# A change to a kernel

A Trainium2 kernel in Tile. Each change is traced through the code before it is run; then its result is given, and at the end why.

## The inputs

From the reference program:

~~~python
kernel_name = 'mk_hybrid_d2_jaxref_r8_bc2f41'
~~~

The reference program's inputs, by name, type and shape:

~~~text
L0_attn_a_x: float32 [4, 512, 128]
L0_attn_a_Wq: float32 [128, 128]
L0_attn_a_Wk: float32 [128, 128]
L0_attn_a_Wv: float32 [128, 128]
L0_attn_a_Wo: float32 [128, 128]
L0_attn_b_Wq: float32 [128, 128]
L0_attn_b_Wk: float32 [128, 128]
L0_attn_b_Wv: float32 [128, 128]
L0_attn_b_Wo: float32 [128, 128]
L0_attn_b_bo: float32 [128]
L0_attn_b_proj: float32 [16, 32, 8]
L0_ffn_gate_w: float32 [8, 128]
L0_ffn_w1: float32 [8, 128, 128]
L0_ffn_b1: float32 [8, 128]
L0_ffn_w2: float32 [8, 128, 128]
L0_ffn_b2: float32 [8, 128]
L0_ffn_w3: float32 [8, 128, 128]
L0_ffn_b3: float32 [8, 128]
L0_ffn_sw1: float32 [256, 128]
L0_ffn_sw2: float32 [256, 128]
L0_ffn_sw3: float32 [128, 256]
L1_attn_a_Wq: float32 [128, 512]
L1_attn_a_Wk: float32 [128, 512]
L1_attn_a_Wv: float32 [128, 512]
L1_attn_a_Wa: float32 [128, 512]
L1_attn_a_ba: float32 [512]
L1_attn_a_Wo: float32 [512, 128]
L1_attn_a_gamma: float32 [128]
L1_attn_a_beta: float32 [128]
L1_attn_b_wq: float32 [128, 128]
L1_attn_b_wk: float32 [128, 128]
L1_attn_b_wv: float32 [128, 128]
L1_attn_b_wo: float32 [128, 128]
L1_attn_b_gn_w: float32 [128]
L1_attn_b_gn_b: float32 [128]
L1_ffn_w_gate: float32 [352, 128]
L1_ffn_w_up: float32 [352, 128]
L1_ffn_w_down: float32 [128, 352]
~~~

## The kernel

This version passes the check below. Parts that the changes do not touch are left out, as marked.

~~~python
from contextlib import ExitStack, contextmanager
import numpy as np
import concourse.bass as bass
import concourse.tile as tile
from concourse import mybir
F32 = mybir.dt.float32
BF16 = mybir.dt.np(mybir.dt.bfloat16)
U32 = mybir.dt.uint32
AF = mybir.ActivationFunctionType
ALU = mybir.AluOpType
AX = mybir.AxisListType
P = 128
B, T = 4, 512
NT = B * T // P
J = T // P
H, DH = 16, 8
NG, HG = 4, 4
M = 32
E = 8
NH, DI = 8, 64
FF, NF, BLK = 352, 3, 16
def _constants():
# ... lines 23 to 33 left out
    c["first"] = np.tile(np.arange(E, 0, -1, dtype=f), (P, 1))
    c["two"] = (r[:, None] // DI == np.arange(2)[None, :]).astype(f)
    lev = np.zeros((P, 6, 64), f)
    for l in range(6):
        right = r[(r >> l) & 1 == 1]
        lev[:, l, :] = ((r[:, None] >> (l + 1)) == (right[None, :] >> (l + 1))) & ((r[:, None] >> l) & 1 == 0)
    c["lev"] = lev.reshape(P, -1)
    lo, hi = f(np.log(1.0 - 0.999)), f(np.log(1.0 - 0.9))
    gam = (f(1.0) - np.exp(np.linspace(lo, hi, H, dtype=f)).astype(f)).astype(np.float64)
    dist = r[None, :] - r[:, None]
    dec = np.where(dist[:, None, :] >= 0, gam[None, :, None] ** np.maximum(dist, 0)[:, None, :], 0.0)
# ... lines 45 to 55 left out
def _heads32(w):
    out = np.zeros(w.shape[:-1] + (H, 32), w.dtype)
    out[..., :DH] = w.reshape(w.shape[:-1] + (H, DH))
    return out.reshape(w.shape[:-1] + (H * 32,))
def _rows32(w):
    t = _heads32(w.T).T.reshape(NG, P, w.shape[1])
    return t.transpose(1, 0, 2).reshape(P, -1)
def _chunks(w):
    return w.reshape(-1, P, w.shape[1]).transpose(1, 0, 2).reshape(P, -1)
def _pad_rows(w, n):
    out = np.zeros((n, w.shape[1]), w.dtype)
    out[:w.shape[0]] = w
    return out
def _arrange(**a):
# ... lines 70 to 78 left out
    o["bo"] = np.tile(a["L0_attn_b_bo"], J)[None, :]
# ... lines 80 to 93 left out
    return {k: np.ascontiguousarray(v) for k, v in o.items()}
def _bc(ap, n):
    return ap.unsqueeze(len(ap.shape)).to_broadcast(list(ap.shape) + [n])
def _over(ap, n):
    return ap.unsqueeze(1).to_broadcast([ap.shape[0], n] + list(ap.shape[1:]))
class Net:
    def __init__(self, ctx, tc, d):
        self.tc, self.nc, self.d = tc, tc.nc, d
        nc = self.nc
        self.acts = ctx.enter_context(tc.tile_pool(name="acts", bufs=1))
        self.stat = ctx.enter_context(tc.tile_pool(name="stat", bufs=2))
        self.psum = None
        self.X = self.acts.tile([P, NT, P], F32, tag="X", name="X")
# ... lines 107 to 112 left out
        self.eps = self.acts.tile([P, 1], F32, tag="eps", name="eps")
        nc.vector.memset(self.eps, 1e-5)
        self.ones = self.acts.tile([1, P], F32, tag="ones", name="ones")
        nc.vector.memset(self.ones, 1.0)
        self.ident = self.k["ident"]
        self.quantized = None
    @contextmanager
    def banks(self, single, pairs):
        pool = lambda name, bufs: self.tc.tile_pool(name=name, bufs=bufs, space=bass.MemoryType.PSUM)
        with ExitStack() as ctx:
            self.psum = ctx.enter_context(pool("psum", single))
            self.pairs = ctx.enter_context(pool("pairs", pairs)) if pairs else None
            yield
    def load(self, pool, names):
        for name in names:
            src = self.d[name]
            self.k[name] = pool.tile(list(src.shape), src.dtype, tag=name, name=self.nm(name))
            self.nc.sync.dma_start(self.k[name], src)
    def nm(self, s):
        self.n += 1
        return f"{s}_{self.n}"
    def bank(self, shape=(P, T)):
        return self.psum.tile(list(shape), F32, tag="bank", name=self.nm("bank"))
    def new(self, pool, shape, tag, **kw):
        return pool.tile(list(shape), F32, tag=tag, name=self.nm(tag), **kw)
    def xb(self, b):
        return self.X[:, b * J:(b + 1) * J, :]
    def rstd(self, var, tag):
        nc = self.nc
        r = self.new(self.stat, var.shape, tag)
        nc.scalar.activation(r, var, AF.Sqrt, bias=self.eps)
        nc.vector.reciprocal(r, r)
        return r
    def norm(self, src):
        nc = self.nc
        mv = self.new(self.stat, [P, NT, 2], "mv")
        for i in range(NT):
            st = self.new(self.stat, [P, 6], "bn", bufs=4)
            nc.vector.bn_stats(st, src(i))
            nc.vector.bn_aggr(mv[:, i, :], st)
        r = self.rstd(mv[:, :, 1], "rstd")
        def make(pool, b, tag):
            xn = self.new(pool, [P, J, P], tag)
            for j in range(J):
                i = b * J + j
                nc.vector.tensor_scalar(xn[:, j, :], src(i), mv[:, i, 0:1], r[:, i:i + 1], ALU.subtract, ALU.mult)
            return xn
        return make
    def transposed(self, pool, xn, tag, scale=None, bias=None):
        nc = self.nc
        out = self.new(pool, [P, T], tag)
        ps = self.bank()
        for j in range(J):
            nc.tensor.transpose(ps[:, j * P:(j + 1) * P], xn[:, j, :], self.ident)
        if scale is None:
            nc.scalar.copy(out, ps)
        else:
            nc.scalar.activation(out, ps, AF.Identity, scale=scale, bias=bias)
        return out
    def xi(self, i):
        return self.X[:, i, :]
    def mm(self, out, lhsT, rhs, start=True, stop=True):
        self.nc.tensor.matmul(out, lhsT=lhsT, rhs=rhs, start=start, stop=stop)
    def add_x(self, b, ps):
        self.nc.vector.tensor_tensor(self.xb(b), self.xb(b), ps.rearrange("p (j d) -> p j d", d=P), ALU.add)
    def attention(self):
        nc, k = self.nc, self.k
        wa = k["wa"]
        wq, wk, wv, wo = (wa[:, i * P:(i + 1) * P] for i in range(4))
        scale = float(np.float32(1.0) / np.sqrt(np.float32(DH)))
        by_query = (((0, 0), (1, P)), ((2, 0),), ((3, 0),))
        by_key = (((0, 0),), ((1, 0), (3, 3 * P)), ((2, 0),))
        ALL = range(HG)
        with ExitStack() as ctx:
            tp = lambda name, bufs: ctx.enter_context(self.tc.tile_pool(name="a_" + name, bufs=bufs))
            big, mid, pt = tp("big", 1), tp("mid", 2), tp("pt", 3)
            pair = lambda: self.pairs.tile([P, 2, T], F32, tag="pair", name=self.nm("pair"))
# ... lines 190 to 200 left out
            ots = {}
            def prepare(b):
                xs = self.transposed(mid, norm(mid, b, "xn"), "xnT")
                for w, pads, t in ((wq, qs, "qc"), (wk, ks, "kc")):
                    ps = self.bank()
                    self.mm(ps, w, xs)
                    c = self.new(mid, [P, T], t)
                    nc.scalar.copy(c, ps)
                    for h in range(H):
                        nc.sync.dma_start(pads[b % 2][32 * (h % HG):32 * (h % HG) + DH, h // HG, :], c[h * DH:(h + 1) * DH, :])
                ps = self.bank()
                for j in range(J):
                    self.mm(ps[:, j * P:(j + 1) * P], xs[:, j * P:(j + 1) * P], wv)
                nc.scalar.copy(vs[b % 2][:, :, :, :DH], ps.rearrange("p (j h d) -> p j h d", j=J, d=DH))
                ots[b] = self.new(mid, [P, NG, T], "ot")
# ... lines 216 to 232 left out
            def shifted(g):
                b, G = divmod(g, NG)
                ps = self.bank()
                for c in range(J):
                    nc.tensor.transpose(ps[:, c * P:(c + 1) * P], tops[g % 2][:, c, :], self.ident)
                qm = self.new(mid, [P, T], "qm")
                nc.vector.tensor_tensor(qm, qs[b % 2][:, G, :], ps, ALU.subtract)
                return qm
            def weigh(g, qm, step):
# ... lines 242 to 251 left out
                for h in range(2):
                    w = pt.tile([P, 2, T], F32, tag=f"w{h}", name=self.nm(f"w{h}"))
# ... lines 254 to 259 left out
                return ws
            def values(g, po, ws, step):
                b, G = divmod(g, NG)
                for c, o in step:
                    for i in ALL:
                        r = slice(32 * i, 32 * i + 32)
                        self.mm(po[r, c * P:], vs[b % 2][:, c, 4 * G + i, :], ws[i // 2][:, i % 2, o:o + T - c * P],
                                start=(c == 0), stop=(step is by_key[-1]))
            def project(b):
                ot = ots.pop(b)
                mg = self.new(mid, [P, J, P], "mg")
                for half in range(2):
                    ps = pair()
                    for jj in range(2):
                        j = 2 * half + jj
                        for G in range(NG):
                            nc.tensor.transpose(ps[:, jj, G * P:(G + 1) * P], ot[:, G, j * P:(j + 1) * P], self.ident)
                    num = ps.rearrange("p j (h r) -> p j h r", r=32)
                    den = self.new(mid, [P, 2, H], "den")
                    nc.vector.tensor_scalar(den, num[:, :, :, DH], 1e-12, None, ALU.max)
                    nc.vector.reciprocal(den, den)
                    nc.vector.tensor_tensor(mg[:, 2 * half:2 * half + 2, :].rearrange("p j (h d) -> p j h d", d=DH),
                                            num[:, :, :, :DH], _bc(den, DH), ALU.mult)
                mT = self.transposed(mid, mg, "mT")
                ps = self.bank()
                for j in range(J):
                    self.mm(ps[:, j * P:(j + 1) * P], mT[:, j * P:(j + 1) * P], wo)
                self.add_x(b, ps)
# ... lines 288 to 314 left out
    def experts(self):
        nc, k = self.nc, self.k
        we, ws = k["we"], k["ws"]
# ... lines 318 to 320 left out
        with ExitStack() as ctx:
            tp = lambda name, bufs: ctx.enter_context(self.tc.tile_pool(name="e_" + name, bufs=bufs))
# ... lines 323 to 342 left out
            def pick(out, x):
                red(m, x, ALU.max)
                tt(out, x, _bc(m, E), ALU.is_equal)
                tt(out, out, first, ALU.mult)
                red(m, out, ALU.max)
                tt(out, out, _bc(m, E), ALU.is_equal)
# ... lines 349 to 356 left out
            for b in range(B):
# ... lines 358 to 378 left out
                waiting = []
                def into_y(src, rhs, begin=False, end=False):
                    for j in range(J):
                        self.mm(py[:, j * P:(j + 1) * P], src[:, j * P:(j + 1) * P], rhs,
                                start=(begin and j == 0), stop=(end and j == J - 1))
                def second(e, h, x3):
                    ps = self.bank()
                    self.mm(ps, w2[:, e * P:(e + 1) * P], h)
                    y = self.new(sm, [P, T], "y")
                    nc.vector.scalar_tensor_tensor(y, ps, b2[:, e:e + 1], x3, ALU.add, ALU.mult)
                    waiting.append((y, self.ident))
                ahead = None
                begun = False
                for e in range(E):
# ... lines 393 to 404 left out
                    if len(waiting) > 1:
                        into_y(*waiting.pop(0), begin=not begun)
                        begun = True
                second(*ahead)
                for c in range(2):
# ... lines 410 to 415 left out
                    nc.vector.tensor_tensor(y, h, p2, ALU.mult)
                    into_y(*waiting.pop(0))
                    waiting.append((y, sw3[:, c * P:(c + 1) * P]))
                while waiting:
                    into_y(*waiting.pop(0), end=not waiting)
                self.add_x(b, py)
    def favor(self):
        nc, k = self.nc, self.k
        wb = k["wb"]
        wq, wk, wv, wo = (wb[:, i * P:(i + 1) * P] for i in range(4))
        pb = wb[:, 4 * P:]
        A = DH + 1
        scale, rm, eps = 1.0 / float(np.sqrt(DH)), 1.0 / float(np.sqrt(M)), 1e-6
        with ExitStack() as ctx:
            tp = lambda name, bufs: ctx.enter_context(self.tc.tile_pool(name="f_" + name, bufs=bufs))
            mid, sm = tp("mid", 2), tp("sm", 3)
            norm = self.norm(self.xi)
            def features(xs, w, tag):
                ps = self.bank()
                self.mm(ps, w, xs)
# ... lines 436 to 454 left out
            for b in range(B):
# ... lines 456 to 465 left out
                W = HG * A
# ... lines 467 to 500 left out
    def gated(self):
        nc, k = self.nc, self.k
        wg = k["wg"]
        wq, wk, wv, wa, wo = (wg[:, i * T:(i + 1) * T] for i in range(5))
        gs = k["gs"]
        lev = k["lev"].bitcast(U32)
        with ExitStack() as ctx:
            tp = lambda name, bufs: ctx.enter_context(self.tc.tile_pool(name="g_" + name, bufs=bufs))
            big, mid, qf, sm = tp("big", 1), tp("mid", 2), tp("qf", 6), tp("sm", 4)
            norm = self.norm(self.xi)
            res = [norm(big, b, f"res{b}") for b in range(B)]
            norm = self.norm(lambda i: res[i // J][:, i % J, :])
            def prepare(b):
                xs = self.transposed(mid, norm(mid, b, "xn"), "xnT", scale=gs[:, NG:NG + 1], bias=gs[:, NG + 1:NG + 2])
                pairs = []
                pd = self.bank([P, J * NG * 4])
                dd = pd.rearrange("p (j q x) -> p j q x", q=NG, x=4)
                for p in range(NG):
                    c = slice(p * P, (p + 1) * P)
                    pq, pk, pa = self.bank(), self.bank(), self.bank()
                    self.mm(pa, wa[:, c], xs)
                    self.mm(pk, wk[:, c], xs)
                    self.mm(pq, wq[:, c], xs)
                    Q, K, A = (self.new(qf, [P, T], n) for n in ("Q", "K", "A"))
                    nc.scalar.activation(A, pa, AF.Sigmoid, bias=gs[:, p:p + 1])
                    nc.scalar.copy(K, pk)
                    kk, qk = self.new(mid, [P, T], "kk"), self.new(mid, [P, T], "qk")
                    nc.scalar.activation(kk, pk, AF.Square)
                    nc.vector.tensor_tensor(qk, pq, K, ALU.mult)
                    nc.vector.tensor_tensor(Q, pq, A, ALU.mult)
                    for j in range(J):
                        t = slice(j * P, (j + 1) * P)
                        self.mm(dd[:, j, p, 0:2], qk[:, t], k["two"])
                        self.mm(dd[:, j, p, 2:4], kk[:, t], k["two"])
                    pairs.append((Q, K, A))
                dg = self.new(mid, [P, J, NG, 2], "dg")
                nc.scalar.copy(dg, dd[:, :, :, 0:2])
                rn = self.new(mid, [P, J, NG, 2], "rn")
                nc.vector.tensor_scalar(rn, dd[:, :, :, 2:4], 1e-24, None, ALU.max)
                nc.scalar.activation(rn, rn, AF.Sqrt)
                nc.vector.reciprocal(rn, rn)
                V = self.new(mid, [P, J, T], "V")
                for j in range(J):
                    ps = self.bank()
                    self.mm(ps, xs[:, j * P:(j + 1) * P], wv)
                    nc.vector.tensor_tensor(V[:, j, :].rearrange("p (h d) -> p h d", d=DI),
                                            ps.rearrange("p (h d) -> p h d", d=DI),
                                            _bc(rn[:, j].rearrange("p q x -> p (q x)"), DI), ALU.mult)
                return pairs, dg, V
            def halves(t, l):
                v = t.rearrange("p (n two w) -> p n two w", two=2, w=1 << l)
                return v[:, :, 0, :], v[:, :, 1, :]
            def attend(b, two, pairs, dg, V, ot):
                heads = [(p, hh) for p in two for hh in range(2)]
                rows = [slice(0, DI), slice(DI, P)]
                W, tot, banks = {}, {}, {}
                for p, hh in heads:
                    w = self.new(sm, [P, J, P], "w", bufs=8)
                    nc.gpsimd.tensor_tensor(w, _over(self.ident, J), _bc(dg[:, :, p, hh], P), ALU.mult)
                    W[p, hh] = [w]
                for p in two:
                    tot[p] = pairs[p][2]
                for l in range(9):
                    for p in two:
                        Q, K, _ = pairs[p]
                        for hh in range(2):
                            r = rows[hh]
                            w = W[p, hh][0]
                            if l < 6:
                                if l % 2 == 0:
                                    banks[p, hh] = self.bank([P, 2, J, 64])
                                ps = banks[p, hh]
                                for c in range(J):
                                    t = slice(c * P, (c + 1) * P)
                                    self.mm(ps[:, l % 2, c, :], K[r, t], halves(Q[r, t], l)[1])
                                out = halves(w.rearrange("p c t -> p (c t)"), l)[1]
                                nb, wd = P >> (l + 1), 1 << l
                                mask = _over(lev[:, l * 64:(l + 1) * 64], J)
                                nc.vector.copy_predicated(
                                    w.rearrange("p c (n two w) -> p c n two w", two=2, w=wd)[:, :, :, 1, :],
                                    mask.rearrange("p c (n w) -> p c n w", w=wd),
                                    ps[:, l % 2].rearrange("p c (n w) -> p c n w", w=wd))
                            elif l == 6:
                                ps = self.bank([DI, J, DI])
                                for c in range(J):
                                    self.mm(ps[:, c, :], K[r, c * P:c * P + DI], Q[r, c * P + DI:(c + 1) * P])
                                nc.scalar.copy(w[:DI, :, DI:], ps)
                            else:
                                n = P if l == 7 else 2 * P
                                ps = self.bank([P, 2, n])
                                for i in range(2):
                                    ks, qs = (2 * i * P, (2 * i + 1) * P) if l == 7 else (i * P, 2 * P)
                                    self.mm(ps[:, i, :], K[r, ks:ks + P], Q[r, qs:qs + n])
                                o = self.new(sm, [P, 2, n], f"w{l}")
                                nc.scalar.copy(o, ps)
                                W[p, hh].append(o)
                        if l < 8:
                            n, wd = T >> (l + 1), 1 << l
                            tl, tr = halves(tot[p], 0)
                            tl, tr = tl.rearrange("p n w -> p (n w)"), tr.rearrange("p n w -> p (n w)")
                            qr, kl = halves(Q, l)[1], halves(K, l)[0]
                            nc.vector.tensor_tensor(qr, qr, _bc(tl, wd), ALU.mult)
                            nc.gpsimd.tensor_tensor(kl, kl, _bc(tr, wd), ALU.mult)
                            if l < 7:
                                t = self.new(sm, [P, n], f"t{l}", bufs=2)
                                nc.gpsimd.tensor_tensor(t, tl, tr, ALU.mult)
                                tot[p] = t
                for p in two:
                    po = self.bank()
                    for hh in range(2):
                        w, w7, w8 = W[p, hh]
                        h = 2 * p + hh
                        v = lambda c: V[:, c, h * DI:(h + 1) * DI]
                        o = po[rows[hh], :]
                        for c in range(J):
                            self.mm(o[:, c * P:(c + 1) * P], v(c), w[:, c, :], start=(c == 0), stop=False)
                        for i in range(2):
                            self.mm(o[:, (2 * i + 1) * P:(2 * i + 2) * P], v(2 * i), w7[:, i, :], start=False, stop=False)
                        for i in range(2):
                            self.mm(o[:, 2 * P:], v(i), w8[:, i, :], start=False, stop=(i == 1))
                    nc.scalar.copy(ot[:, p, :], po)
            ready = prepare(0)
            for b in range(B):
                nc.gpsimd.tensor_tensor(self.xb(b), self.xb(b), res[b], ALU.add)
                ot = self.new(big, [P, NG, T], "ot")
                attend(b, (0, 1), *ready, ot)
                attend(b, (2, 3), *ready, ot)
                ready = prepare(b + 1) if b + 1 < B else None
                ps = self.bank()
                for j in range(J):
                    for p in range(NG):
                        self.mm(ps[:, j * P:(j + 1) * P], ot[:, p, j * P:(j + 1) * P], wo[:, p * P:(p + 1) * P],
                                start=(p == 0), stop=(p == NG - 1))
                self.add_x(b, ps)
    def fp4(self, pool, dst, src):
        nc = self.nc
        n = src.shape[1]
        nb = n // BLK
        blk = lambda t: t.rearrange("p (n k) -> p n k", k=BLK)
        ts, stt = nc.vector.tensor_scalar, nc.vector.scalar_tensor_tensor
        sc, rc = self.new(pool, [P, nb], f"sc{n}"), self.new(pool, [P, nb], f"rc{n}")
        nc.vector.tensor_reduce(sc, blk(src), AX.X, ALU.max, apply_absolute_value=True)
        ts(sc, sc, 1.0 / 6.0, 1e-12, ALU.mult, ALU.max)
        nc.vector.reciprocal(rc, sc)
        ts(sc, sc, 0.5, None, ALU.mult)
        z, a, s, u = (self.new(pool, [P, n], f"{t}{n}") for t in "zasu")
        nc.gpsimd.tensor_tensor(blk(z), blk(src), _bc(rc, BLK), ALU.mult)
        nc.scalar.activation(a, z, AF.Abs)
        ts(s, a, 0.25, None, ALU.is_gt)
        ts(u, a, 5.0, 2.0, ALU.is_gt, ALU.mult)
        stt(s, a, 0.75, s, ALU.is_gt, ALU.add)
        stt(u, a, 3.5, u, ALU.is_gt, ALU.add)
        stt(s, a, 1.25, s, ALU.is_gt, ALU.add)
        stt(u, a, 2.5, u, ALU.is_gt, ALU.add)
        stt(s, a, 1.75, s, ALU.is_gt, ALU.add)
        stt(s, u, 2.0, s, ALU.mult, ALU.add)
        stt(s.bitcast(U32), z.bitcast(U32), 0x80000000, s.bitcast(U32), ALU.bitwise_and, ALU.bitwise_or)
        nc.gpsimd.tensor_tensor(blk(dst), blk(s), _bc(sc, BLK), ALU.mult)
    def quantized_weights(self):
# ... lines 660 to 662 left out
        wT = self.acts.tile([P, 2 * FF], F32, tag="fwT", name="fwT")
        dT = self.acts.tile([P, NF * P], F32, tag="fdT", name="fdT")
        with self.tc.tile_pool(name="qw", bufs=1) as pool:
# ... lines 666 to 684 left out
    def fp4_ffn(self):
        nc = self.nc
        wT, dT = self.quantized_weights()
        with ExitStack() as ctx:
            tp = lambda name, bufs: ctx.enter_context(self.tc.tile_pool(name="q_" + name, bufs=bufs))
# ... lines 690 to 733 left out
    def retention(self):
        nc, k = self.nc, self.k
        wr = k["wr"]
        wq, wk = wr[:, :P], wr[:, P:2 * P]
        o = 2 * P
        wqp, wkp, wvp, wo = (wr[:, o + i * T:o + (i + 1) * T] for i in range(4))
        gw, gb = (wr[:, o + 4 * T + i * NG:o + 4 * T + (i + 1) * NG] for i in range(2))
        dec = k["dec"].rearrange("p (h t) -> p h t", t=P)
        with ExitStack() as ctx:
            tp = lambda name, bufs: ctx.enter_context(self.tc.tile_pool(name="r_" + name, bufs=bufs))
# ... lines 744 to 746 left out
            def states(b):
                xnT[b] = xs = self.transposed(mid, norm(mid, b, "xn"), "xnT")
                ps = self.bank()
                self.mm(ps, wq, xs)
                qd = self.new(mid, [P, T], "qd")
                nc.vector.tensor_tensor(qd, ps, k["qdec"], ALU.mult)
                v = self.new(mid, [P, J, T], "v")
                pk = self.bank([P, J, P])
                for j in range(J):
                    t = slice(j * P, (j + 1) * P)
                    self.mm(pk[:, j, :], xs[:, t], wk)
                    ps = self.bank()
                    self.mm(ps, xs[:, t], wvp)
                    nc.scalar.copy(v[:, j, :], ps)
                kd = self.new(mid, [P, J, P], "kd")
                nc.vector.tensor_tensor(kd, pk, _over(k["kdec"], J), ALU.mult)
                S = [None]
                for c in range(J - 1):
                    ps = self.bank()
                    self.mm(ps, kd[:, c, :], v[:, c, :])
                    s = self.new(mid, [P, T], f"S{c}")
                    nc.vector.tensor_tensor(s, ps, k["same"], ALU.mult)
                    if c:
                        nc.vector.scalar_tensor_tensor(s, S[c], k["cdec"], s, ALU.mult, ALU.add)
                    S.append(s)
                return qd, v, S
            def weigh(b, G):
# ... lines 774 to 789 left out
                return ws
            def values(G, ws, qd, v, S, y):
                po = self.bank()
                for c in range(J):
                    t = slice(c * P, (c + 1) * P)
                    if c:
                        self.mm(po[:, t], S[c][:, G * P:(G + 1) * P], qd[:, t], stop=False)
                    for i in range(HG):
                        h = 4 * G + i
                        self.mm(po[32 * i:32 * i + 32, t], v[:, c, 32 * h:32 * h + 32], ws[i][:, c, :], start=(c == 0))
                nc.scalar.copy(y[:, G, :], po)
# ... lines 801 to 843 left out
    def store(self, out):
        ov = out.rearrange("(n p) d -> p n d", p=P)
        for b in range(B):
            self.nc.sync.dma_start(ov[:, b * J:(b + 1) * J, :], self.xb(b))
LAYERS = (
    (("attention", "experts", "favor", "experts"),
     ("wa", "kone", "identb", "lateb", "ws", "first", "we", "b3", "wb", "mhalf", "own", "bo")),
    (("gated", "fp4_ffn", "retention", "fp4_ffn"),
     ("gs", "wg", "two", "lev", "wf", "wr", "qdec", "kdec", "same", "cdec", "dec", "avg")),
)
BANKS = {"attention": (2, 3)}
def program(tc, d, out, layers=LAYERS):
    with ExitStack() as ctx:
        net = Net(ctx, tc, d)
        for i, (stages, names) in enumerate(layers):
            with tc.tile_pool(name=f"layer{i}", bufs=1, reuse_waits="tile") as pool:
                net.load(pool, names)
                for s in stages:
                    with net.banks(*BANKS.get(s, (8, 0))):
                        getattr(net, s)()
        net.store(out)
def kernel(**inputs):
# ... lines 866 to 869 left out
    for name, a in {**_arrange(**inputs), **_constants()}.items():
        arrays[f"in_{name}_dram"] = a
        d[name] = nc.dram_tensor(f"in_{name}_dram", a.shape, mybir.dt.from_np(a.dtype), kind="ExternalInput").ap()
    out = nc.dram_tensor("out_0_dram", (B * T, P), F32, kind="ExternalOutput").ap()
# ... lines 874 to 878 left out
~~~

## The check

Each version is built for the chip and then run in the instruction-level simulator with its race detector on. The run must end, and the outputs must be finite and agree with the reference within bounds. A version can fail by a data race, a semaphore race, a deadlock, NaN or inf, wrong values, a read of memory that it has not written, or a refusal by the build. The simulator fills memory that was never written with NaN and refuses most reads of bytes that still belong to an earlier tile. Tile gives a tile its slot at its first write; tiles of one tag take their slots in the order in which the code first writes them, while other ready work may be reordered; a deadlock over slots is found when the kernel is built. The race detector takes semaphore waits and drains, with what follows from them, as order. Queue order serves between TensorE's matmuls and transposes, except in the row-tile case below; on another engine it does not order a compute instruction's write after an earlier compute instruction's read, whatever the distance. It also counts as data races, when nothing orders them, two engines on one PSUM bank and 32-partition quadrant, reads included; two matmuls from different row tiles of one tiling mode into one bank and quadrant; and two Pool instructions in which different Q7 cores both read or both write the same 16 partitions, the cores being counted from each operand's start partition. A wait on an engine's compute instruction covers its earlier compute instructions. Most reads of SBUF or PSUM bytes last written under another tensor's name are refused, padding included.

## Change 1, to the kernel above

~~~diff
--- before.py
+++ after.py
@@ -38,6 +38,7 @@
         right = r[(r >> l) & 1 == 1]
         lev[:, l, :] = ((r[:, None] >> (l + 1)) == (right[None, :] >> (l + 1))) & ((r[:, None] >> l) & 1 == 0)
     c["lev"] = lev.reshape(P, -1)
+    c["tri"] = r[:, None] <= r[None, :]
     lo, hi = f(np.log(1.0 - 0.999)), f(np.log(1.0 - 0.9))
     gam = (f(1.0) - np.exp(np.linspace(lo, hi, H, dtype=f)).astype(f)).astype(np.float64)
     dist = r[None, :] - r[:, None]
@@ -114,6 +115,8 @@
         nc.vector.memset(self.eps, 1e-5)
         self.ones = self.acts.tile([1, P], F32, tag="ones", name="ones")
         nc.vector.memset(self.ones, 1.0)
+        self.onesp = self.acts.tile([P, 1], F32, tag="onesp", name="onesp")
+        nc.vector.memset(self.onesp, 1.0)
         self.ident = self.k["ident"]
         self.quantized = None
     @contextmanager
@@ -500,138 +503,299 @@
                 self.add_x(b, ps)
     def gated(self):
         nc, k = self.nc, self.k
-        wg = k["wg"]
+        wg, gs = k["wg"], k["gs"]
         wq, wk, wv, wa, wo = (wg[:, i * T:(i + 1) * T] for i in range(5))
+        tri = k["tri"].bitcast(U32)
+        tt = nc.vector.tensor_tensor
+        rows = [slice(0, DI), slice(DI, P)]
+        chunks = [slice(c * P, (c + 1) * P) for c in range(J)]
+        with ExitStack() as ctx:
+            tp = lambda c, name, bufs: c.enter_context(self.tc.tile_pool(name="g_" + name, bufs=bufs))
+            big, mid = tp(ctx, "big", 1), tp(ctx, "mid", 2)
+            mv = self.new(big, [P, NT, 2], "mv")
+            for i in range(NT):
+                st = self.new(self.stat, [P, 6], "bn", bufs=4)
+                nc.vector.bn_stats(st, self.xi(i))
+                nc.vector.bn_aggr(mv[:, i, :], st)
+            r1 = self.rstd(mv[:, :, 1], "rstd")
+            r2 = self.new(big, [P, NT], "r2")
+            tt(r2, mv[:, :, 1], r1, ALU.mult)
+            tt(r2, r2, r1, ALU.mult)
+            r2 = self.rstd(r2, "rstd2")
+            tt(r2, r2, r1, ALU.mult)
+            nba = self.new(big, [P, NG], "nba")
+            nc.vector.tensor_scalar(nba, gs[:, :NG], -1.0, None, ALU.mult)
+            run = self.new(big, [P, J, P], "run")
+            nc.gpsimd.memset(run, 1.0)
+            nc.gpsimd.memset(run[:, :, 0:1], 0.0)
+            run = run.rearrange("p c t -> p (c t)")
+            same = self.new(big, [P, P], "same")
+            nc.gpsimd.memset(same, 0.0)
+            for r in rows:
+                nc.gpsimd.memset(same[r, r], 1.0)
+            edge = self.new(big, [P, B, 2, NG, J], "edge")
+            rn = self.new(big, [P, B, J, NG, 2], "rn")
+            xs, D, KD = [], [], []
+            def scaled(pool, b, tag, r):
+                xn = self.new(pool, [P, J, P], tag)
+                for j in range(J):
+                    i = b * J + j
+                    nc.vector.tensor_scalar(xn[:, j, :], self.xi(i), mv[:, i, 0:1], r[:, i:i + 1], ALU.subtract, ALU.mult)
+                return xn
+            def gates(b):
+                xs.append(self.new(big, [P, T], f"xs{b}"))
+                ps = self.bank()
+                xn = scaled(mid, b, "xn", r2)
+                for j in range(J):
+                    nc.tensor.transpose(ps[:, chunks[j]], xn[:, j, :], self.ident)
+                nc.scalar.activation(xs[b], ps, AF.Identity, scale=gs[:, NG:NG + 1], bias=gs[:, NG + 1:NG + 2])
+                C = self.new(mid, [P, NG, T], "C")
+                D.append(self.new(big, [P, NG, T], f"D{b}"))
+                for p in range(NG):
+                    ps = self.bank()
+                    self.mm(ps, wa[:, p * P:(p + 1) * P], xs[b])
+                    nc.scalar.activation(C[:, p, :], ps, AF.Exp, scale=-1.0, bias=nba[:, p:p + 1])
+                ed = self.new(mid, [P, NG, T], "ed")
+                for h in range(2):
+                    two = slice(2 * h, 2 * h + 2)
+                    nc.scalar.activation(C[:, two, :], C[:, two, :], AF.Ln, bias=1.0)
+                    for p in (2 * h, 2 * h + 1):
+                        nc.vector.tensor_tensor_scan(C[:, p, :], run, C[:, p, :], 0.0, ALU.mult, ALU.add)
+                    for p in (2 * h, 2 * h + 1):
+                        c = C[:, p, :].rearrange("p (c t) -> p c t", t=P)
+                        nc.gpsimd.tensor_tensor(D[b][:, p, :].rearrange("p (c t) -> p c t", t=P), c,
+                                                _bc(c[:, :, P // 2 - 1], P), ALU.subtract)
+                    nc.scalar.activation(ed[:, two, :], D[b][:, two, :], AF.Exp)
+                ends = lambda t, i: t.rearrange("p g (c t) -> p g c t", t=P)[:, :, :, i]
+                nc.gpsimd.tensor_copy(edge[:, b, 0], ends(C, P // 2 - 1))
+                nc.gpsimd.tensor_copy(edge[:, b, 1], ends(D[b], P - 1))
+                return ed
+            def keys(b, ed):
+                KD.append(self.new(big, [P, NG, T], f"KD{b}"))
+                pd = self.bank([P, J, NG, 2])
+                for p in range(NG):
+                    ps = self.bank()
+                    self.mm(ps, wk[:, p * P:(p + 1) * P], xs[b])
+                    kk = self.new(mid, [P, T], "kk")
+                    nc.scalar.activation(kk, ps, AF.Square)
+                    tt(KD[b][:, p, :], ps, ed[:, p, :], ALU.mult)
+                    for j in range(J):
+                        self.mm(pd[:, j, p, :], kk[:, chunks[j]], k["two"])
+                nc.vector.tensor_scalar(rn[:, b], pd, 1e-24, None, ALU.max)
+            with self.tc.manual_schedule(engines={mybir.EngineType.PE}):
+                eds = {0: gates(0), 1: gates(1)}
+                keys(0, eds.pop(0))
+                eds[2] = gates(2)
+                keys(1, eds.pop(1))
+                eds[3] = gates(3)
+                keys(2, eds.pop(2))
+                ok = self.new(big, [P, B * 2 * NG * J], "ok")
+                nc.vector.tensor_scalar(ok, edge.rearrange("p b e g c -> p (b e g c)"), 30.0, None, ALU.is_le)
+                one = self.new(big, [P, 1], "one")
+                nc.vector.tensor_reduce(one, ok, AX.X, ALU.min)
+                ps = self.bank([1, 1])
+                self.mm(ps, one, self.onesp)
+                flag = big.tile([1, 1], mybir.dt.int32, tag="flag", name=self.nm("flag"))
+                nc.vector.tensor_scalar(flag, ps, P - 0.5, None, ALU.is_ge)
+                keys(3, eds.pop(3))
+                nc.scalar.activation(rn, rn, AF.Sqrt)
+                nc.vector.reciprocal(rn, rn)
+            def by_token(pool, b, j, V):
+                ps = self.bank()
+                self.mm(ps, xs[b][:, chunks[j]], wv)
+                tt(V[:, j, :].rearrange("p (h d) -> p h d", d=DI), ps.rearrange("p (h d) -> p h d", d=DI),
+                   _bc(rn[:, b, j].rearrange("p q x -> p (q x)"), DI), ALU.mult)
+            def project(b, pool, ot):
+                res = scaled(pool, b, "res", r1)
+                nc.gpsimd.tensor_tensor(self.xb(b), self.xb(b), res, ALU.add)
+                ps = self.bank()
+                for j in range(J):
+                    for p in range(NG):
+                        self.mm(ps[:, chunks[j]], ot[:, p, chunks[j]], wo[:, p * P:(p + 1) * P],
+                                start=(p == 0), stop=(p == NG - 1))
+                self.add_x(b, ps)
+            fine = nc.values_load(flag, min_val=0, max_val=1)
+            with self.tc.If(fine > 0) as choice:
+                with ExitStack() as arm:
+                    self.chunked(arm, tp, D, KD, edge, same, tri, wq, xs, by_token, project)
+            with choice.Else():
+                with ExitStack() as arm:
+                    self.closed(arm, tp, wq, wk, wa, xs, by_token, project)
+    def chunked(self, arm, tp, D, KD, edge, same, tri, wq, xs, by_token, project):
+        nc = self.nc
+        tt = nc.vector.tensor_tensor
+        rows = [slice(0, DI), slice(DI, P)]
+        chunks = [slice(c * P, (c + 1) * P) for c in range(J)]
+        once, two, sm = tp(arm, "once", 1), tp(arm, "two", 2), tp(arm, "three", 3)
+        ws = [self.new(once, [P, 2, T], f"w{i}") for i in range(3)]
+        for w in ws:
+            nc.gpsimd.memset(w, 0.0)
+        done = 0
+        def prepare(b, st):
+            st.update(Q=self.new(two, [P, NG, T], "Q"), V=self.new(two, [P, J, T], "V"), R=[None],
+                      K=self.new(once, [P, NG, J - 1, P], "kt"))
+            f = self.new(two, [P, J - 1, NG], "f")
+            def queries(p):
+                if p == 0:
+                    for h in range(2):
+                        nc.scalar.activation(D[b][:, 2 * h:2 * h + 2, :], D[b][:, 2 * h:2 * h + 2, :], AF.Exp, scale=-1.0)
+                    nc.gpsimd.tensor_tensor(f.rearrange("p c g -> p g c"), edge[:, b, 0, :, 1:], edge[:, b, 1, :, :J - 1], ALU.add)
+                    nc.scalar.activation(f, f, AF.Exp, scale=-1.0)
+                ps = self.bank()
+                self.mm(ps, wq[:, p * P:(p + 1) * P], xs[b])
+                tt(st["Q"][:, p, :], ps, D[b][:, p, :], ALU.mult)
+            def keys(p):
+                ps = self.bank([P, J - 1, P])
+                for c in range(J - 1):
+                    nc.tensor.transpose(ps[:, c, :], KD[b][:, p, chunks[c]], self.ident)
+                nc.scalar.copy(st["K"][:, p], ps)
+            def states(c):
+                fm = self.new(two, [P, NG, P], "fm")
+                nc.gpsimd.tensor_tensor(fm, _over(same, NG), _bc(f[:, c, :], P), ALU.mult)
+                ps = self.bank([P, NG, P])
+                for p in range(NG):
+                    self.mm(ps[:, p, :], st["K"][:, p, c, :], st["V"][:, c, p * P:(p + 1) * P])
+                r = self.new(two, [P, NG, P], f"R{c}")
+                if c:
+                    tt(r, ps, st["R"][c], ALU.add)
+                    tt(r, r, fm, ALU.mult)
+                else:
+                    tt(r, ps, fm, ALU.mult)
+                st["R"].append(r)
+            order = [lambda p=p: queries(p) for p in range(NG)]
+            order += [lambda j=j: by_token(two, b, j, st["V"]) for j in range(J)]
+            order += [lambda p=p: keys(p) for p in range(NG)]
+            order += [lambda c=c: states(c) for c in range(J - 1)]
+            return order
+        def scores(b, st, p):
+            nonlocal done
+            ps = self.pairs.tile([P, 2, J, P], F32, tag="pair", name=self.nm("pair"))
+            for c in range(J):
+                for hh in range(2):
+                    self.mm(ps[:, hh, c, :], KD[b][rows[hh], p, chunks[c]], st["Q"][rows[hh], p, chunks[c]])
+            w = ws[done % 3]
+            done += 1
+            flat = lambda t: t.rearrange("p h (c t) -> p (h c) t", t=P)
+            nc.vector.copy_predicated(flat(w), _over(tri, 2 * J), ps.rearrange("p h c t -> p (h c) t"))
+            return w
+        def values(b, st, p, w, ot):
+            po = self.bank()
+            for c in range(1, J):
+                self.mm(po[:, chunks[c]], st["R"][c][:, p, :], st["Q"][:, p, chunks[c]], stop=False)
+            for c in range(J):
+                for hh in range(2):
+                    h = 2 * p + hh
+                    self.mm(po[rows[hh], chunks[c]], st["V"][:, c, h * DI:(h + 1) * DI], w[:, hh, chunks[c]], start=(c == 0))
+            nc.scalar.copy(ot[:, p, :], po)
+        with self.tc.manual_schedule(engines={mybir.EngineType.PE}):
+            st = {}
+            for piece in prepare(0, st):
+                piece()
+            for b in range(B):
+                ot = self.new(once, [P, NG, T], "ot")
+                after = {}
+                todo = prepare(b + 1, after) if b + 1 < B else []
+                ahead = None
+                for p in range(NG):
+                    now = scores(b, st, p)
+                    for piece in todo[4 * p:4 * p + 4]:
+                        piece()
+                    if ahead is not None:
+                        values(b, st, p - 1, ahead, ot)
+                    ahead = now
+                values(b, st, NG - 1, ahead, ot)
+                project(b, two, ot)
+                st = after
+    def closed(self, arm, tp, wq, wk, wa, xs, by_token, project):
+        nc, k = self.nc, self.k
         gs = k["gs"]
         lev = k["lev"].bitcast(U32)
-        with ExitStack() as ctx:
-            tp = lambda name, bufs: ctx.enter_context(self.tc.tile_pool(name="g_" + name, bufs=bufs))
-            big, mid, qf, sm = tp("big", 1), tp("mid", 2), tp("qf", 6), tp("sm", 4)
-            norm = self.norm(self.xi)
-            res = [norm(big, b, f"res{b}") for b in range(B)]
-            norm = self.norm(lambda i: res[i // J][:, i % J, :])
-            def prepare(b):
-                xs = self.transposed(mid, norm(mid, b, "xn"), "xnT", scale=gs[:, NG:NG + 1], bias=gs[:, NG + 1:NG + 2])
-                pairs = []
-                pd = self.bank([P, J * NG * 4])
-                dd = pd.rearrange("p (j q x) -> p j q x", q=NG, x=4)
-                for p in range(NG):
-                    c = slice(p * P, (p + 1) * P)
-                    pq, pk, pa = self.bank(), self.bank(), self.bank()
-                    self.mm(pa, wa[:, c], xs)
-                    self.mm(pk, wk[:, c], xs)
-                    self.mm(pq, wq[:, c], xs)
-                    Q, K, A = (self.new(qf, [P, T], n) for n in ("Q", "K", "A"))
-                    nc.scalar.activation(A, pa, AF.Sigmoid, bias=gs[:, p:p + 1])
-                    nc.scalar.copy(K, pk)
-                    kk, qk = self.new(mid, [P, T], "kk"), self.new(mid, [P, T], "qk")
-                    nc.scalar.activation(kk, pk, AF.Square)
-                    nc.vector.tensor_tensor(qk, pq, K, ALU.mult)
-                    nc.vector.tensor_tensor(Q, pq, A, ALU.mult)
-                    for j in range(J):
-                        t = slice(j * P, (j + 1) * P)
-                        self.mm(dd[:, j, p, 0:2], qk[:, t], k["two"])
-                        self.mm(dd[:, j, p, 2:4], kk[:, t], k["two"])
-                    pairs.append((Q, K, A))
-                dg = self.new(mid, [P, J, NG, 2], "dg")
-                nc.scalar.copy(dg, dd[:, :, :, 0:2])
-                rn = self.new(mid, [P, J, NG, 2], "rn")
-                nc.vector.tensor_scalar(rn, dd[:, :, :, 2:4], 1e-24, None, ALU.max)
-                nc.scalar.activation(rn, rn, AF.Sqrt)
-                nc.vector.reciprocal(rn, rn)
-                V = self.new(mid, [P, J, T], "V")
-                for j in range(J):
-                    ps = self.bank()
-                    self.mm(ps, xs[:, j * P:(j + 1) * P], wv)
-                    nc.vector.tensor_tensor(V[:, j, :].rearrange("p (h d) -> p h d", d=DI),
-                                            ps.rearrange("p (h d) -> p h d", d=DI),
-                                            _bc(rn[:, j].rearrange("p q x -> p (q x)"), DI), ALU.mult)
-                return pairs, dg, V
-            def halves(t, l):
-                v = t.rearrange("p (n two w) -> p n two w", two=2, w=1 << l)
-                return v[:, :, 0, :], v[:, :, 1, :]
-            def attend(b, two, pairs, dg, V, ot):
-                heads = [(p, hh) for p in two for hh in range(2)]
-                rows = [slice(0, DI), slice(DI, P)]
-                W, tot, banks = {}, {}, {}
-                for p, hh in heads:
-                    w = self.new(sm, [P, J, P], "w", bufs=8)
-                    nc.gpsimd.tensor_tensor(w, _over(self.ident, J), _bc(dg[:, :, p, hh], P), ALU.mult)
-                    W[p, hh] = [w]
-                for p in two:
-                    tot[p] = pairs[p][2]
-                for l in range(9):
-                    for p in two:
-                        Q, K, _ = pairs[p]
-                        for hh in range(2):
-                            r = rows[hh]
-                            w = W[p, hh][0]
-                            if l < 6:
-                                if l % 2 == 0:
-                                    banks[p, hh] = self.bank([P, 2, J, 64])
-                                ps = banks[p, hh]
-                                for c in range(J):
-                                    t = slice(c * P, (c + 1) * P)
-                                    self.mm(ps[:, l % 2, c, :], K[r, t], halves(Q[r, t], l)[1])
-                                out = halves(w.rearrange("p c t -> p (c t)"), l)[1]
-                                nb, wd = P >> (l + 1), 1 << l
-                                mask = _over(lev[:, l * 64:(l + 1) * 64], J)
-                                nc.vector.copy_predicated(
-                                    w.rearrange("p c (n two w) -> p c n two w", two=2, w=wd)[:, :, :, 1, :],
-                                    mask.rearrange("p c (n w) -> p c n w", w=wd),
-                                    ps[:, l % 2].rearrange("p c (n w) -> p c n w", w=wd))
-                            elif l == 6:
-                                ps = self.bank([DI, J, DI])
-                                for c in range(J):
-                                    self.mm(ps[:, c, :], K[r, c * P:c * P + DI], Q[r, c * P + DI:(c + 1) * P])
-                                nc.scalar.copy(w[:DI, :, DI:], ps)
-                            else:
-                                n = P if l == 7 else 2 * P
-                                ps = self.bank([P, 2, n])
-                                for i in range(2):
-                                    ks, qs = (2 * i * P, (2 * i + 1) * P) if l == 7 else (i * P, 2 * P)
-                                    self.mm(ps[:, i, :], K[r, ks:ks + P], Q[r, qs:qs + n])
-                                o = self.new(sm, [P, 2, n], f"w{l}")
-                                nc.scalar.copy(o, ps)
-                                W[p, hh].append(o)
-                        if l < 8:
-                            n, wd = T >> (l + 1), 1 << l
-                            tl, tr = halves(tot[p], 0)
-                            tl, tr = tl.rearrange("p n w -> p (n w)"), tr.rearrange("p n w -> p (n w)")
-                            qr, kl = halves(Q, l)[1], halves(K, l)[0]
-                            nc.vector.tensor_tensor(qr, qr, _bc(tl, wd), ALU.mult)
-                            nc.gpsimd.tensor_tensor(kl, kl, _bc(tr, wd), ALU.mult)
-                            if l < 7:
-                                t = self.new(sm, [P, n], f"t{l}", bufs=2)
-                                nc.gpsimd.tensor_tensor(t, tl, tr, ALU.mult)
-                                tot[p] = t
-                for p in two:
-                    po = self.bank()
-                    for hh in range(2):
-                        w, w7, w8 = W[p, hh]
-                        h = 2 * p + hh
-                        v = lambda c: V[:, c, h * DI:(h + 1) * DI]
-                        o = po[rows[hh], :]
+        rows = [slice(0, DI), slice(DI, P)]
+        sm = tp(arm, "closed", 1)
+        def halves(t, l):
+            v = t.rearrange("p (n two w) -> p n two w", two=2, w=1 << l)
+            return v[:, :, 0, :], v[:, :, 1, :]
+        def attend(b, p, V, ot):
+            c = slice(p * P, (p + 1) * P)
+            pq, pk, pa = self.bank(), self.bank(), self.bank()
+            self.mm(pa, wa[:, c], xs[b])
+            self.mm(pk, wk[:, c], xs[b])
+            self.mm(pq, wq[:, c], xs[b])
+            Q, K, tot, qk = (self.new(sm, [P, T], n) for n in ("Q", "K", "A", "qk"))
+            nc.scalar.activation(tot, pa, AF.Sigmoid, bias=gs[:, p:p + 1])
+            nc.scalar.copy(K, pk)
+            nc.vector.tensor_tensor(qk, pq, K, ALU.mult)
+            nc.vector.tensor_tensor(Q, pq, tot, ALU.mult)
+            pd = self.bank([P, J, 2])
+            for j in range(J):
+                self.mm(pd[:, j, :], qk[:, j * P:(j + 1) * P], k["two"])
+            dg = self.new(sm, [P, J, 2], "dg")
+            nc.scalar.copy(dg, pd)
+            W = []
+            for hh in range(2):
+                w = self.new(sm, [P, J, P], f"w{hh}")
+                nc.gpsimd.tensor_tensor(w, _over(self.ident, J), _bc(dg[:, :, hh], P), ALU.mult)
+                W.append([w])
+            for l in range(9):
+                for hh in range(2):
+                    r = rows[hh]
+                    w = W[hh][0]
+                    if l < 6:
+                        ps = self.bank([P, J, 64])
                         for c in range(J):
-                            self.mm(o[:, c * P:(c + 1) * P], v(c), w[:, c, :], start=(c == 0), stop=False)
+                            t = slice(c * P, (c + 1) * P)
+                            self.mm(ps[:, c, :], K[r, t], halves(Q[r, t], l)[1])
+                        wd = 1 << l
+                        mask = _over(lev[:, l * 64:(l + 1) * 64], J)
+                        nc.vector.copy_predicated(
+                            w.rearrange("p c (n two w) -> p c n two w", two=2, w=wd)[:, :, :, 1, :],
+                            mask.rearrange("p c (n w) -> p c n w", w=wd),
+                            ps.rearrange("p c (n w) -> p c n w", w=wd))
+                    elif l == 6:
+                        ps = self.bank([DI, J, DI])
+                        for c in range(J):
+                            self.mm(ps[:, c, :], K[r, c * P:c * P + DI], Q[r, c * P + DI:(c + 1) * P])
+                        nc.scalar.copy(w[:DI, :, DI:], ps)
+                    else:
+                        n = P if l == 7 else 2 * P
+                        ps = self.bank([P, 2, n])
                         for i in range(2):
-                            self.mm(o[:, (2 * i + 1) * P:(2 * i + 2) * P], v(2 * i), w7[:, i, :], start=False, stop=False)
-                        for i in range(2):
-                            self.mm(o[:, 2 * P:], v(i), w8[:, i, :], start=False, stop=(i == 1))
-                    nc.scalar.copy(ot[:, p, :], po)
-            ready = prepare(0)
-            for b in range(B):
-                nc.gpsimd.tensor_tensor(self.xb(b), self.xb(b), res[b], ALU.add)
-                ot = self.new(big, [P, NG, T], "ot")
-                attend(b, (0, 1), *ready, ot)
-                attend(b, (2, 3), *ready, ot)
-                ready = prepare(b + 1) if b + 1 < B else None
-                ps = self.bank()
-                for j in range(J):
-                    for p in range(NG):
-                        self.mm(ps[:, j * P:(j + 1) * P], ot[:, p, j * P:(j + 1) * P], wo[:, p * P:(p + 1) * P],
-                                start=(p == 0), stop=(p == NG - 1))
-                self.add_x(b, ps)
+                            ks, qs = (2 * i * P, (2 * i + 1) * P) if l == 7 else (i * P, 2 * P)
+                            self.mm(ps[:, i, :], K[r, ks:ks + P], Q[r, qs:qs + n])
+                        o = self.new(sm, [P, 2, n], f"w{l}{hh}")
+                        nc.scalar.copy(o, ps)
+                        W[hh].append(o)
+                if l < 8:
+                    n, wd = T >> (l + 1), 1 << l
+                    tl, tr = halves(tot, 0)
+                    tl, tr = tl.rearrange("p n w -> p (n w)"), tr.rearrange("p n w -> p (n w)")
+                    qr, kl = halves(Q, l)[1], halves(K, l)[0]
+                    nc.vector.tensor_tensor(qr, qr, _bc(tl, wd), ALU.mult)
+                    nc.gpsimd.tensor_tensor(kl, kl, _bc(tr, wd), ALU.mult)
+                    if l < 7:
+                        t = self.new(sm, [P, n], f"t{l}")
+                        nc.gpsimd.tensor_tensor(t, tl, tr, ALU.mult)
+                        tot = t
+            po = self.bank()
+            for hh in range(2):
+                w, w7, w8 = W[hh]
+                h = 2 * p + hh
+                v = lambda c: V[:, c, h * DI:(h + 1) * DI]
+                o = po[rows[hh], :]
+                for c in range(J):
+                    self.mm(o[:, c * P:(c + 1) * P], v(c), w[:, c, :], start=(c == 0), stop=False)
+                for i in range(2):
+                    self.mm(o[:, (2 * i + 1) * P:(2 * i + 2) * P], v(2 * i), w7[:, i, :], start=False, stop=False)
+                for i in range(2):
+                    self.mm(o[:, 2 * P:], v(i), w8[:, i, :], start=False, stop=(i == 1))
+            nc.scalar.copy(ot[:, p, :], po)
+        for b in range(B):
+            ot, V = self.new(sm, [P, NG, T], "ot"), self.new(sm, [P, J, T], "V")
+            for j in range(J):
+                by_token(sm, b, j, V)
+            for p in range(NG):
+                attend(b, p, V, ot)
+            project(b, sm, ot)
     def fp4(self, pool, dst, src):
         nc = self.nc
         n = src.shape[1]
@@ -848,10 +1012,10 @@
 LAYERS = (
     (("attention", "experts", "favor", "experts"),
      ("wa", "kone", "identb", "lateb", "ws", "first", "we", "b3", "wb", "mhalf", "own", "bo")),
-    (("gated", "fp4_ffn", "retention", "fp4_ffn"),
-     ("gs", "wg", "two", "lev", "wf", "wr", "qdec", "kdec", "same", "cdec", "dec", "avg")),
+    (("gated", "fp4_ffn"), ("gs", "wg", "two", "tri", "lev", "wf")),
+    (("retention", "fp4_ffn"), ("wr", "qdec", "kdec", "same", "cdec", "dec", "avg")),
 )
-BANKS = {"attention": (2, 3)}
+BANKS = {"attention": (2, 3), "gated": (4, 2)}
 def program(tc, d, out, layers=LAYERS):
     with ExitStack() as ctx:
         net = Net(ctx, tc, d)
~~~

### Trace

1. The hunks in order.
 - `c["tri"]`: a new [128,128] constant.
 - `onesp`: a new [P,1] tile in `acts`, memset to 1.0.
 - `gated`: rewritten. The new pools are `g_big` (1 buf) and `g_mid` (2 bufs). It has PE manual schedules, an int32 `flag` and an `If`/`Else`. It holds `xs`, `D`, `KD`, `edge` and `rn` for all four batches.
 - `chunked`: new pools `once` (1), `two` (2) and `three` (3, with no tile). It uses `pairs` PSUM tiles and three rotating score tiles.
 - `closed`: the old level algorithm, in one pool `closed` (1).
 - `LAYERS`: the second layer is split, so `wr`, `qdec`, `kdec`, `dec` and others leave the layer in which `gated` runs, and `tri` joins it.
 - `BANKS`: `gated` becomes (4, 2).

2. `tri`. Its comparison yields bool, and `k["tri"].bitcast(U32)` needs a 4-byte dtype to keep 128 columns. `two` and `lev` are float by their own lines, while `tri` has no `.astype(f)`. The end of `_constants` and the body of `kernel` are left out, so whether a cast happens is unseen and nothing rests on it. If it is cast, 1.0 is nonzero bits and 0.0 is zero bits. The mask is key row <= query column, which is the causal side.

3. PSUM count. `single` = 4 gives four 2 KiB banks. `pairs` = 2 of [P,2,4,128] fp32 is 4 KiB each, so four banks. The total is 8 of 8. In `keys`, `pd` is held while `ps` rotates, which takes two or more of the four, so that closes.

4. Gates arithmetic. `C` = exp(-(a+bias)), then Ln(C+1), which is -log sigmoid. `run` is 0 at t=0 of each chunk and 1 elsewhere, so the scan state is 0*state + C at columns 0, 128, 256 and 384. This resets per chunk. `D` subtracts column 63. `edge[:, b, 0]` holds the cumulative value at 63, and `edge[:, b, 1]` holds D at 127. The writers are all before `ok`: `gates(3)` precedes the reduction, and b=0..3 × 2 × 4 × 4 = 128 floats are all written. `rn[:, b]` is written by `keys(0..3)` before the Sqrt. Both close by program order tracked under Tile.

5. The flag. `self.mm(ps, one, self.onesp)` has lhsT [128,1] and rhs [128,1], so it gives [1,1], the number of partitions that pass. `is_ge` against 127.5 gives 1 only when all 128 pass. `onesp` is memset in `__init__`. Which arm runs depends on the gate biases in `gs`, arranged in left-out lines.

6. Scores. For each c and hh, the operands sit on rows 0-63 or 64-127, which are different row tiles. The output is `ps[:, hh, c, :]`, and hh selects a 2 KiB half, hence its own bank. The two row tiles never share a bank. `copy_predicated` writes into `ws[done % 3]`, memset to 0. The unmasked cells stay zero on every reuse, as `tri` is the same each time. At b=0, for p=0, 1 and 2 the slots are 0, 1 and 2, and p=3 reuses 0 after `values(p=0)` was issued at p=1. Sound.

7. Values, by hand. `mm` defaults to start=True. The first loop issues `self.mm(po[:, chunks[c]], st["R"][c]..., stop=False)` for c=1, 2 and 3, each with start. The Trainium skill's page "PSUM — Partial Sum Buffer" says that `first_mm` clears the written-bits of the whole 2 KiB bank over the quadrants written, and leaves the data. After c=1, chunk 1 has its bits set. c=2 clears chunk 1's bits and sets chunk 2's, and c=3 leaves only chunk 3's set. Then c=0, hh=0 with start=True clears quadrants 0-1, chunk 3 included, and hh=1 clears quadrants 2-3. The c=1 write with start=False meets clear bits, so it overwrites the R product. The same holds for c=2 and c=3, so every inter-chunk contribution is lost. `retention` differs: there the R write of chunk c is followed at once by its additions, before the next start. On a chip this gives finite wrong values if the kernel builds and the `chunked` arm runs.

8. SBUF space, since four batches of `D` and `KD` are kept. Bytes per partition:
 - `g_big`: `D` is 4 × (4·512·4 = 8192) = 32768, and `KD` is 32768. `xs` is 4·2048 = 8192 and `run` is 2048. `same`, `edge`, `rn` and `ok` are 512 each, 2048 in all. `mv`, `r2`, `nba`, `one` and `flag` take about 290. The sum is about 78110.
 - `g_mid`: `xn` 2048 + `C` 8192 + `ed` 8192 + `kk` 2048 = 20480, times 2 = 40960.
 - `once`: `w0`-`w2` 3·4096 = 12288, `kt` 4·3·128·4 = 6144, and `ot` 8192, for 26624.
 - `two`: `Q` 8192 + `V` 8192 + `f` about 64 + `fm` 2048 + `R0`-`R2` 6144 + `res` 2048 = 26688, times 2 = 53376.
 These four pools give about 199070.

9. Do these overlap in life? `tp(ctx, "mid", 2)` is entered on `ctx`, and the `If` with both arms lies inside that `with`. So `g_mid` is still open when `once` and `two` open. The arm stacks are separate, so `closed` does not add to `chunked`. The sum stands.

10. The enclosing tiles. `X` is 16·128·4 = 8192, giving 207262. `wg` is sliced to 5·512 columns = 10240 bytes, giving 217502. `lev` 1536 and `tri` 512 (if fp32) give 219550. `ident`, `ones` and the `stat` pool add over 1000 more, and `wf` and the `acts` tiles `fwT` (2816) and `fdT` (1536) still more. The Trainium skill's page "SBUF — State Buffer" gives 224 KiB per partition, about 208 KiB = 212992 usable after the descriptor scratch. The printed tiles exceed that by about 6.5 KB before `wf` is counted.

11. Would the split of `LAYERS` save it? It removes `wr` (2312·4 = 9248), `dec` (8192), `qdec` and others, and none of these is in the sum above. If the scratch were not reserved, the limit would be 229376. The printed tiles with `fwT` and `fdT` come to about 225600, and `wf`, whose size is left out, would decide. `kernel`'s builder settings are left out too.

12. The `closed` arm needs far less: single-buffered 2 KiB tiles plus `ot` and `V`. It raises no further space demand. In `project`, each chunk group is finished before the next start, so it is sound.

13. Weighing. Two faults stand. The space total is over the usable SBUF whichever arm is taken at run time, and it would be met first, when the build lays out the pools. Behind it lies the lost accumulation in `values`, which on a chip would give wrong values in a build that fits and runs `chunked`. The forecast is a refusal by the build for lack of SBUF space, with wrong values as the alternative.

Verdict before the run: the build refuses it (chance of passing: 6 in 100).

### Result

The version was refused by the build.

~~~text
ValueError: Not enough space for pool "g_two" with 52.125 kb per partition, max_allocated=0 in MemoryType.SB. There was 35.125 kb per partition left
  Pool allocated at kernel.py:513
  line 1039, in kernel: program(tc, d, out)
  line 1020, in program: with ExitStack() as ctx:
~~~

## Trying a fix

Steps 8 to 10 found it: "g_two" is step 8's 53376 bytes, 52.125 KB, against 35.125 left. Step 9's open `g_mid` serves only `gates` and `keys`; closing it before the `If` frees 40 KB. Step 7's starts are mended, and a partition-64 Pool memset moves to VectorE.

~~~diff
--- before.py
+++ after.py
@@ -512,5 +512,7 @@
         with ExitStack() as ctx:
             tp = lambda c, name, bufs: c.enter_context(self.tc.tile_pool(name="g_" + name, bufs=bufs))
-            big, mid = tp(ctx, "big", 1), tp(ctx, "mid", 2)
+            big = tp(ctx, "big", 1)
+            front = ctx.enter_context(ExitStack())
+            mid = tp(front, "mid", 2)
             mv = self.new(big, [P, NT, 2], "mv")
             for i in range(NT):
@@ -533,5 +535,5 @@
             nc.gpsimd.memset(same, 0.0)
             for r in rows:
-                nc.gpsimd.memset(same[r, r], 1.0)
+                nc.vector.memset(same[r, r], 1.0)
             edge = self.new(big, [P, B, 2, NG, J], "edge")
             rn = self.new(big, [P, B, J, NG, 2], "rn")
@@ -615,4 +617,5 @@
                                 start=(p == 0), stop=(p == NG - 1))
                 self.add_x(b, ps)
+            front.close()
             fine = nc.values_load(flag, min_val=0, max_val=1)
             with self.tc.If(fine > 0) as choice:
@@ -681,7 +684,7 @@
         def values(b, st, p, w, ot):
             po = self.bank()
-            for c in range(1, J):
-                self.mm(po[:, chunks[c]], st["R"][c][:, p, :], st["Q"][:, p, chunks[c]], stop=False)
             for c in range(J):
+                if c:
+                    self.mm(po[:, chunks[c]], st["R"][c][:, p, :], st["Q"][:, p, chunks[c]], stop=False)
                 for hh in range(2):
                     h = 2 * p + hh
~~~

With `g_mid` closed, 75.125 KB stand open to `g_two`'s 52.125; `closed` needs about 38 KB and gets more. Arm tiles now reuse bytes of `g_mid`, for which Tile has to carry waits into both arms. Each chunk in `values` now finishes before the next start. The VectorE memset removes writes by different Q7 cores to partitions 64 to 127. The unseen dtype of `tri` and the runtime branch remain the chief risks. Chance of passing: 66 in 100.

The patched version passed the check.

The run confirms that the space suffices once `g_mid` closes early; the patched version was not run on a chip. The patch cures the refusal and keeps the change's design. Neither the new order of starts in `values` nor the VectorE memset of `same` was tested alone, and the arm taken is not shown, so the run does not show that either was needed. The passing run settles that the unseen dtype of `tri` did not stop the build.

## Why change 1 failed

The rule comes from the message and the patched run: a pool must fit in what the pools still open leave, whichever arm runs, and a pool whose tiles are dead still counts until it is closed. Before the change, `gated` opened its four pools together, kept of its large tensors only `res` for all batches, at 2 KB a batch, and opened no later pool on top of finished scratch.

On a chip. The build refuses this version, so no program exists and nothing reaches a chip.

The trace in hindsight. The forecast was right, by the right cause. Steps 8 and 9 decided it and hold: the space for `two` was counted exactly, and `g_mid` was found still open.

Step 10 reached an excess of about 6.5 KB from the printed tiles; the message shows 17 KB. The rest likely lies in tiles that the step names but does not add and in tiles whose sizes are left out, such as `wf`. Step 11 left the limit open on those lines, and the result settles that the space does not suffice. Step 2's doubt about `tri` did not matter to the build: the patched version leaves its line alone and passes.

Step 7's second fault follows from the printed starts, and the patched version mends it by adding each chunk's products right after its R product. The first run ended in the build, so its effect was not seen. No step looks at the Pool memsets of `same`: in the one that starts at partition 64, other Q7 cores write partitions 64 to 127 than in the full memset before it.

To carry over. When a change opens new pools or enlarges open ones, add up in bytes every pool still open on an enclosing stack, including scratch pools whose tiles are already dead.
